# Query phase tail: share of the second-norm applies given to the scalar engine, and issue of the last group's attention transposes

A Trainium2 kernel in raw Bass for eight cores, reviewed for correctness before it was run.

## The reference

~~~python
import numpy as np
import jax
import jax.numpy as jnp
def _softmax(x, axis=-1):
    return jax.nn.softmax(x, axis=axis)
def _gelu(x):
    return jax.nn.gelu(x, approximate=True)
def _silu(x):
    return jax.nn.silu(x)
def _sigmoid(x):
    return jax.nn.sigmoid(x)
def _layernorm(x, axis=-1, eps=1e-5):
    m = jnp.mean(x, axis=axis, keepdims=True)
    v = jnp.var(x, axis=axis, keepdims=True)
    return (x - m) / jnp.sqrt(v + eps)
def _scatter_add(tgt, idx, src, axis=0):
    return tgt.at[idx].add(src)
def _segment_sum(src, seg, n):
    return jax.ops.segment_sum(src, seg, n)
kernel_name = 'mk_seq_preln_d1_jaxref_1024_888129'
def setup_inputs(seed: int = 0):
    np.random.seed(seed)
    _w = jnp.asarray
    def _L0_attn_setup():
        import jax, jax.numpy as jnp
        import numpy as np
        B, N, DIM = (2, 4096, 1024)
        H, DH, F = (16, 64, 256)
        key = jax.random.key(seed)
        ks = jax.random.split(key, 12)
        s = 1.0 / np.sqrt(DIM)
        inp = {'x': jax.random.normal(ks[0], (B, N, DIM), jnp.float32), 'Wq': jax.random.normal(ks[1], (DIM, H * DH), jnp.float32) * s, 'bq': jax.random.normal(ks[2], (H * DH,), jnp.float32) * 0.02, 'Wk': jax.random.normal(ks[3], (DIM, H * DH), jnp.float32) * s, 'bk': jax.random.normal(ks[4], (H * DH,), jnp.float32) * 0.02, 'Wv': jax.random.normal(ks[5], (DIM, H * DH), jnp.float32) * s, 'bv': jax.random.normal(ks[6], (H * DH,), jnp.float32) * 0.02, 'Wproj': jax.random.normal(ks[7], (H * DH, DIM), jnp.float32) * s, 'bproj': jax.random.normal(ks[8], (DIM,), jnp.float32) * 0.02, 'wq_feat': jax.random.normal(ks[9], (DH, F), jnp.float32) / np.sqrt(DH), 'wk_feat': jax.random.normal(ks[10], (DH, F), jnp.float32) / np.sqrt(DH)}
        return inp
    _L0_attn_in = _L0_attn_setup()
    def _L0_ffn_setup():
        import jax, jax.numpy as jnp
        import numpy as np
        D_MODEL = 1024
        D_FF = 4096
        NUM_EXPERTS = 8
        B, N = (16, 1024)
        key = jax.random.key(seed)
        ks = jax.random.split(key, 7)
        s_in = 1.0 / np.sqrt(D_MODEL)
        s_ff = 1.0 / np.sqrt(D_FF)
        return {'x': jax.random.normal(ks[0], (B, N, D_MODEL), dtype=jnp.float32), 'Wr': jax.random.uniform(ks[1], (D_MODEL, NUM_EXPERTS), jnp.float32, -s_in, s_in), 'br': jax.random.uniform(ks[2], (NUM_EXPERTS,), jnp.float32, -s_in, s_in), 'W1': jax.random.uniform(ks[3], (NUM_EXPERTS, D_MODEL, D_FF), jnp.float32, -s_in, s_in), 'b1': jax.random.uniform(ks[4], (NUM_EXPERTS, D_FF), jnp.float32, -s_in, s_in), 'W2': jax.random.uniform(ks[5], (NUM_EXPERTS, D_FF, D_MODEL), jnp.float32, -s_ff, s_ff), 'b2': jax.random.uniform(ks[6], (NUM_EXPERTS, D_MODEL), jnp.float32, -s_ff, s_ff)}
    _L0_ffn_in = _L0_ffn_setup()
    _d = {
        "L0_attn_x": _L0_attn_in["x"],
        "L0_attn_Wq": _L0_attn_in["Wq"],
        "L0_attn_bq": _L0_attn_in["bq"],
        "L0_attn_Wk": _L0_attn_in["Wk"],
        "L0_attn_bk": _L0_attn_in["bk"],
        "L0_attn_Wv": _L0_attn_in["Wv"],
        "L0_attn_bv": _L0_attn_in["bv"],
        "L0_attn_Wproj": _L0_attn_in["Wproj"],
        "L0_attn_bproj": _L0_attn_in["bproj"],
        "L0_attn_wq_feat": _L0_attn_in["wq_feat"],
        "L0_attn_wk_feat": _L0_attn_in["wk_feat"],
        "L0_ffn_Wr": _L0_ffn_in["Wr"],
        "L0_ffn_br": _L0_ffn_in["br"],
        "L0_ffn_W1": _L0_ffn_in["W1"],
        "L0_ffn_b1": _L0_ffn_in["b1"],
        "L0_ffn_W2": _L0_ffn_in["W2"],
        "L0_ffn_b2": _L0_ffn_in["b2"],
    }
    _x0 = _d["L0_attn_x"]
    _d["L0_attn_x"] = jax.random.normal(jax.random.fold_in(jax.random.key(seed), 1), (8, 8192, 1024), dtype=_x0.dtype)
    del _x0
    return _d
def reference(L0_attn_x, L0_attn_Wq, L0_attn_bq, L0_attn_Wk, L0_attn_bk, L0_attn_Wv, L0_attn_bv, L0_attn_Wproj, L0_attn_bproj, L0_attn_wq_feat, L0_attn_wk_feat, L0_ffn_Wr, L0_ffn_br, L0_ffn_W1, L0_ffn_b1, L0_ffn_W2, L0_ffn_b2):
    def _L0_attn_ref(x, Wq, bq, Wk, bk, Wv, bv, Wproj, bproj, wq_feat, wk_feat):
        import jax, jax.numpy as jnp
        import numpy as np
        B, N, DIM = (2, 4096, 1024)
        H, DH, F = (16, 64, 256)
        b, n, _ = x.shape
        q = (x @ Wq + bq).reshape(b, n, H, DH)
        k = (x @ Wk + bk).reshape(b, n, H, DH)
        v = (x @ Wv + bv).reshape(b, n, H, DH)
        q_prime = jnp.exp(jnp.einsum('bnhd,df->bnhf', q, wq_feat))
        k_prime = jnp.exp(jnp.einsum('bnhd,df->bnhf', k, wk_feat))
        k_sum = k_prime.sum(axis=1)
        D_inv = 1.0 / (jnp.einsum('bnhf,bhf->bnh', q_prime, k_sum) + 1e-06)
        context = jnp.einsum('bnhf,bnhd->bhfd', k_prime, v)
        out = jnp.einsum('bnhf,bhfd,bnh->bnhd', q_prime, context, D_inv)
        out = out.reshape(b, n, H * DH)
        return out @ Wproj + bproj
    def _L0_ffn_ref(x, Wr, br, W1, b1, W2, b2):
        import jax, jax.numpy as jnp
        import numpy as np
        D_MODEL = 1024
        D_FF = 4096
        NUM_EXPERTS = 8
        B, N = (16, 1024)
        scores = jnp.einsum('bh,he->be', x.mean(axis=1), Wr) + br
        top1 = jnp.argmax(scores, axis=-1)
        w1 = W1[top1]
        c1 = b1[top1]
        w2 = W2[top1]
        c2 = b2[top1]
        h = jax.nn.relu(jnp.einsum('bnh,bhf->bnf', x, w1) + c1[:, None, :])
        out = jnp.einsum('bnf,bfh->bnh', h, w2) + c2[:, None, :]
        return out
    x = L0_attn_x
    x = x + _L0_attn_ref(_layernorm(x, axis=-1), L0_attn_Wq, L0_attn_bq, L0_attn_Wk, L0_attn_bk, L0_attn_Wv, L0_attn_bv, L0_attn_Wproj, L0_attn_bproj, L0_attn_wq_feat, L0_attn_wk_feat)
    x = x + _L0_ffn_ref(_layernorm(x, axis=-1), L0_ffn_Wr, L0_ffn_br, L0_ffn_W1, L0_ffn_b1, L0_ffn_W2, L0_ffn_b2)
    return x
~~~

## The kernel before

This version passed the check below.

Parts that the change does not touch are left out, as marked.

~~~python
import contextlib
import numpy as np
import ml_dtypes
import concourse.bass as bass
import concourse.mybir as mybir
from concourse.bass_utils import run_bass_kernel_spmd
F32 = mybir.dt.float32
BF16 = mybir.dt.bfloat16
I32 = mybir.dt.int32
AF = mybir.ActivationFunctionType
ALU = mybir.AluOpType
AXX = mybir.AxisListType.X
N_CORES = 8
SEQ = 8192
D = 1024
H = 16
FD = 256
DFF = 4096
NEXP = 8
TG = 512
NG = SEQ // TG
NSUB = SEQ // 128
NU = 8 * NG
TC = 256
NCT = SEQ // TC
LAG_Q = 7
LAG_N = 2
LAG_P = 12
RING = 4
NSLOT = NU + LAG_P + 8
Y_ACT = range(52, 63)
KB = 1024
SMALL0 = 16512
MAIN0 = 20352
MAIN_END = MAIN0 + 204 * KB
W1_BLOCKS = [(0, 1), (1, 2), (2, 3), (3, 4), (4, 6), (6, 8),
             (8, 12), (12, 16), (16, 24), (24, 32)]
W2_BLOCKS = [(0, 8), (8, 18), (18, 25), (25, 32)]
TILES = [(0, 1), (2,)] + [(h, h + 1) for h in range(3, NCT - 1, 2)] + [(NCT - 1,)]
F1_ORDER = [(t, fc) for f0, f1e in W1_BLOCKS for t in range(2) for fc in range(f0, f1e)]
F1_ORDER += [(t, fc) for t in range(2, len(TILES)) for fc in range(32)]
F1_POS = {tf: i for i, tf in enumerate(F1_ORDER)}
F1_DONE = [max(F1_POS[(t, fc)] for fc in range(32)) + 1 for t in range(len(TILES))]
TILE_OF = {h: t for t, hs in enumerate(TILES) for h in hs}
def build_program():
    nc = bass.Bass("TRN2", target_bir_lowering=False)
    x_d = nc.dram_tensor("x", [SEQ, D], F32, kind="ExternalInput")
    wq_d = nc.dram_tensor("wq", [2, 128, 8, 512], F32, kind="ExternalInput")
    wk_d = nc.dram_tensor("wk", [2, 128, 8, 512], F32, kind="ExternalInput")
    wv_d = nc.dram_tensor("wv", [2, 128, 8, 512], F32, kind="ExternalInput")
    wp_d = nc.dram_tensor("wp", [2, 128, 8, 512], F32, kind="ExternalInput")
    bc_d = nc.dram_tensor("bcols", [128, 16], F32, kind="ExternalInput")
    bvr_d = nc.dram_tensor("bvrep", [128, D], F32, kind="ExternalInput")
    bpr_d = nc.dram_tensor("bprep", [128, D], F32, kind="ExternalInput")
    wqf_d = nc.dram_tensor("wqf", [128, FD], F32, kind="ExternalInput")
    wkf_d = nc.dram_tensor("wkf", [128, FD], F32, kind="ExternalInput")
    wr_d = nc.dram_tensor("wr", [128, 512], F32, kind="ExternalInput")
    rc_d = nc.dram_tensor("rconst", [128, 24], F32, kind="ExternalInput")
    w1_d = nc.dram_tensor("w1", [NEXP * 32, 128, D], F32, kind="ExternalInput")
    b1_d = nc.dram_tensor("b1", [NEXP * 32, 128], F32, kind="ExternalInput")
    w2_d = nc.dram_tensor("w2", [NEXP * DFF, D], F32, kind="ExternalInput")
    b2_d = nc.dram_tensor("b2", [NEXP * 32, 32], F32, kind="ExternalInput")
    eye_d = nc.dram_tensor("eyebf", [128, 128], BF16, kind="ExternalInput")
    out_d = nc.dram_tensor("out", [SEQ, D], F32, kind="ExternalOutput")
    x1_scr = nc.dram_tensor("x1scr", [SEQ, D], F32, kind="Internal")
    xn_scr = nc.dram_tensor("xnscr", [NG, 128, 8, TG], BF16, kind="Internal")
    y_scr = nc.dram_tensor("yscr", [SEQ, D], BF16, kind="Internal")
    ctx = contextlib.ExitStack()
    def at(name, shape, dt, off):
        return nc.alloc_sbuf_tensor_at(name, shape, dt, offset=off)
    small_at = [SMALL0]
    def small(name, shape, dt):
        n = 4 * int(np.prod(shape[1:]))
        t = at(name, shape, dt, small_at[0])
        small_at[0] += (n + 31) // 32 * 32
        assert small_at[0] <= MAIN0
        return t
    def main(name, shape, dt, kb):
        return at(name, shape, dt, MAIN0 + int(kb * KB))
    def sem(name):
        return ctx.enter_context(nc.semaphore(name))
    epscol = small("epscol", [128, 1], F32)
    seq128 = small("seq128", [128, 128], F32)
    part = small("part", [128, 1], F32)
    self32 = small("self32", [128, 136], F32)
    selb = small("selb", [128, 136], BF16)
    dsm = small("dsm", [128, 8], F32)
    rec = small("rec", [128, 8], F32)
    rc = small("rconst_s", [128, 24], F32)
    cand = small("cand", [128, 8], F32)
    smax = small("smax", [128, 1], F32)
    eseli = small("eseli", [128, 1], I32)
    b1selT = small("b1selT", [128, 32], F32)
    bcols = small("bcols_s", [128, 16], F32)
    bkc, bqc = bcols[:, 0:8], bcols[:, 8:16]
    warm = small("warm", [128, 1], F32)
    bst = small("bst", [128, 48], F32)
    mv = [small(f"mv{i}", [128, 8], F32) for i in range(2)]
    lnv = [small(f"lnv{i}", [128, 4], F32) for i in range(2)]
    rstd = [small(f"rstd{i}", [128, 4], F32) for i in range(2)]
    bsty = small("bsty", [128, 48], F32)
    mvy = small("mvy", [128, 8], F32)
    lnvy = small("lnvy", [128, 4], F32)
    rstdy = small("rstdy", [128, 4], F32)
    nmy = small("nmy", [128, 4], F32)
    nmry = small("nmry", [128, 4], F32)
    wk = main("wk_s", [128, 2, 8, 512], BF16, 0)
    wv = main("wv_s", [128, 2, 8, 512], BF16, 16)
    wq = main("wq_s", [128, 2, 8, 512], BF16, 32)
    wp = main("wp_s", [128, 2, 8, 512], BF16, 48)
    xnT = [main(f"xnT{i}", [128, 8, TG], BF16, 64 + 8 * i) for i in range(2)]
    kT = main("kT", [128, 8, TG], BF16, 80)
    v = [main(f"v{i}", [128, 4, H, 65], BF16, 88 + 8.125 * i) for i in range(2)]
    kp = [main(f"kp{i}", [128, 2, 1024], BF16, 104.25 + 4 * i) for i in range(2)]
    ctxacc = main("ctxacc", [128, 32, 65], F32, 112.25)
    xa = [main(f"xa{i}", [128, D], F32, 128.25 + 4 * i) for i in range(8)]
    xn = [main(f"xn{i}", [128, 4, D], BF16, 160.25 + 8 * i) for i in range(2)]
    bvrep = main("bvrep_s", [128, D], F32, 176.25)
    attk = [main(f"attk{i}", [128, 4, D], BF16, 8 * i) for i in range(2)]
    yacc = main("yacc", [128, D], F32, 122)
    attT = [main(f"attT{i}", [128, 8, TG], BF16, 16 + 8 * i) for i in range(2)]
    qT = main("qT", [128, 8, TG], BF16, 80)
    xb = [main(f"xb{i}", [128, D], F32, 88 + 4 * i) for i in range(8)]
    wr = main("wr_s", [128, 512], F32, 120)
    qp = [main(f"qp{i}", [128, 2048], BF16, 128.25 + 4 * i) for i in range(RING)]
    y = [main(f"y{i}", [128, D], BF16, 172.25 + 2 * i) for i in range(8)]
    b0 = 188.25
    eye = main("eye", [128, 128], BF16, b0)
    wqf = main("wqf_s", [128, FD], BF16, b0 + 0.25)
    wkf = main("wkf_s", [128, FD], BF16, b0 + 0.75)
    ctxT = main("ctxT", [128, 32, 65], BF16, b0 + 1.25)
    bprep = main("bprep_s", [128, D], F32, b0 + 7.25)
    dsb = main("dsb", [128, TG], F32, b0 + 11.25)
    w1 = main("w1_s", [128, 32, 8, 128], BF16, 0)
    yta = main("yta", [128, 8, 2 * TC], BF16, 64)
    ytb = main("ytb", [128, 8, TC], BF16, 72)
    x1c = [main(f"x1c{i}", [128, D], F32, 76 + 4 * i) for i in range(3)]
    b2rep = main("b2rep", [128, D], F32, 88)
    w2a = main("w2a", [128, 18, D], BF16, 92)
    w2b = main("w2b", [128, 14, D], BF16, 176)
    w2 = [w2a[:, i, :] for i in range(18)] + [w2b[:, i, :] for i in range(14)]
    hb = [main(f"hb{i}", [128, 32, TC], BF16, 128 + 16 * i) for i in range(3)]
    PF = [ctx.enter_context(nc.psum_tensor(f"pf{i}", [128, 1024], F32)) for i in range(2)]
    PK = ctx.enter_context(nc.psum_tensor("pk", [128, 512], F32))
    PV = ctx.enter_context(nc.psum_tensor("pv", [128, 512], F32))
    PN = ctx.enter_context(nc.psum_tensor("pn", [128, 1024], F32))
    PC, PT = PN[:, 0:512], PN[:, 512:1024]
    W_ALT = NU - LAG_P - LAG_Q + 1
    PTb = [b.bitcast(BF16) for b in (PT, PC, PF[1][:, 0:512], PF[1][:, 512:1024])]
    PNv = PN[:, :].rearrange("p (b c) -> p b c", c=512)[:, :, 0:260
                                                        ].rearrange("p b (k d) -> p b k d", d=65)
    PKV = [PK[:, :], PV[:, :]]
    P1 = [PF[0][:, 0:512], PF[0][:, 512:1024], PF[1][:, 0:512], PF[1][:, 512:1024]]
    P2 = [PK[:, :], PV[:, :], PC, PT]
    s_eye = sem("s_eye")
    s_bc = sem("s_bcols")
    s_bv = sem("s_bv")
    s_const = sem("s_const")
    s_wkf = sem("s_wkf")
    s_wqf = sem("s_wqf")
    s_wk = [sem(f"s_wk{i}") for i in range(2)]
    s_wv = [sem(f"s_wv{i}") for i in range(2)]
    s_wq = sem("s_wq")
    s_wp = sem("s_wp")
    s_ms = sem("s_memset")
    s_d = sem("s_dve_chain")
    s_xa = [sem(f"s_xa{i}") for i in range(8)]
    s_va = sem("s_va")
    s_ln = sem("s_ln")
    s_rstd = sem("s_rstd")
    s_aff = sem("s_aff")
    s_tp = sem("s_tp")
    s_tev = sem("s_tev")
    s_xtr = [sem(f"s_xtr{i}") for i in range(2)]
    s_xst = [sem(f"s_xst{i}") for i in range(2)]
    s_kmm = sem("s_kmm")
    s_kev = sem("s_kev")
    s_vmm = sem("s_vmm")
    s_vev = sem("s_vev")
    s_kf = sem("s_kf")
    s_kexp = sem("s_kexp")
    s_ctx = sem("s_ctx")
    s_cev = sem("s_cev")
    s_xnl = [sem(f"s_xnl{i}") for i in range(2)]
    s_qmm = sem("s_qmm")
    s_qev = sem("s_qev")
    s_qf = sem("s_qf")
    s_qexp = sem("s_qexp")
    s_n = sem("s_n")
    s_att = sem("s_att")
    s_atr = [sem(f"s_atr{i}") for i in range(4)]
    s_pr = sem("s_pr")
    s_xb = [sem(f"s_xb{i}") for i in range(8)]
    s_xbp = sem("s_xbp")
    s_x1 = sem("s_x1")
    s_x1st = [sem(f"s_x1st{i}") for i in range(8)]
    s_vy = sem("s_vy")
    s_rstdy = sem("s_rstdy")
    s_yd = sem("s_y_dve")
    s_ya = sem("s_y_act")
    s_nmr = sem("s_nmr")
    s_yacc = sem("s_yacc")
    s_ysm = sem("s_ysm")
    s_wr = sem("s_wr")
    s_yst = [sem(f"s_yst{i}") for i in range(8)]
    s_rdve = sem("s_router_dve")
    s_rpe = sem("s_router_pe")
    s_gb1 = sem("s_gb1")
    s_gb2 = sem("s_gb2")
    s_gw1 = [sem(f"s_gw1_{i}") for i in range(len(W1_BLOCKS))]
    s_gw2 = [sem(f"s_gw2_{i}") for i in range(4)]
    s_yta = sem("s_yta")
    s_ytb = sem("s_ytb")
    s_x1c = [sem(f"s_x1c{i}") for i in range(3)]
    s_f1 = sem("s_f1")
    s_hev = sem("s_hev")
    s_f2 = sem("s_f2")
    s_oc = sem("s_oc")
    s_ost = [sem(f"s_ost{i}") for i in range(3)]
    N_CONST = 2
    def p_bank(w):
        return PK[:, :] if w >= W_ALT and w % 2 == 1 else PV[:, :]
    def wait_y(eng, n):
        if n in Y_ACT:
            eng.wait_ge(s_ya, n - Y_ACT[0] + 1)
        elif n < Y_ACT[0]:
            eng.wait_ge(s_yd, n + 1)
        else:
            eng.wait_ge(s_yd, n + 1 - len(Y_ACT))
    def sp_prog(sp):
        def load_xa(n):
            if n >= 8:
                sp.wait_ge(s_aff, n - 7)
            sp.dma_start(out=xa[n % 8][:, :], in_=x_d[n * 128:(n + 1) * 128, :]
                         ).then_inc(s_xa[n % 8], 16)
        def load_xn(g):
            sp.wait_ge(s_xst[g % 2], 16 * (NG // 2))
            if g < 2:
                sp.wait_ge(s_vmm, 8 * (NG - 1 + g))
            else:
                sp.wait_ge(s_qmm, 8 * (g - 1))
            sp.dma_start(out=xnT[g % 2][:, :, :], in_=xn_scr[g]).then_inc(s_xnl[g % 2], 16)
        sp.dma_start(out=eye[:, :], in_=eye_d[:, :]).then_inc(s_eye, 16)
        for n in range(4):
            load_xa(n)
        sp.dma_start(out=bcols[:, :], in_=bc_d[:, :]).then_inc(s_bc, 16)
        sp.wait_ge(s_wk[0], 16)
        sp.dma_start(out=bvrep[:, :], in_=bvr_d[:, :]).then_inc(s_bv, 16)
        for n in range(4, 8):
            load_xa(n)
        sp.wait_ge(s_wv[1], 16)
        for n in range(8, 16):
            load_xa(n)
        sp.dma_start(out=bprep[:, :], in_=bpr_d[:, :]).then_inc(s_const, 16)
        sp.dma_start(out=rc[:, :], in_=rc_d[:, :]).then_inc(s_const, 16)
        for g in range(NG):
            if 4 <= g + 2 < NG:
                for s in range(4):
                    load_xa(4 * (g + 2) + s)
            if g < 2:
                sp.wait_ge(s_tev, 8 * (g + 1))
            else:
                for s in range(4):
                    sp.wait_ge(s_aff, 4 * g + s + 1)
                    if s == 0:
                        sp.wait_ge(s_kmm, 8 * (g - 1))
                        sp.wait_ge(s_vmm, 8 * (g - 1))
                        sp.wait_ge(s_xst[g % 2], 16 * (g // 2))
                    sp.dma_start_transpose(out=xnT[g % 2][:, :, s * 128:(s + 1) * 128],
                                           in_=xn[g % 2][:, s, :]).then_inc(s_xtr[g % 2], 16)
                sp.wait_ge(s_xtr[g % 2], 64 * (g // 2))
            sp.dma_start(out=xn_scr[g], in_=xnT[g % 2][:, :, :]).then_inc(s_xst[g % 2], 16)
        load_xn(0)
        load_xn(1)
        for u in range(NSLOT + 1):
            if u % 8 == 1 and 2 <= (u + 15) // 8 < NG:
                load_xn((u + 15) // 8)
            if u % 2 == 1 and 0 <= (u - LAG_P + 8) // 2 < NSUB:
                n = (u - LAG_P + 8) // 2
                if n < 8:
                    sp.wait_ge(s_cev, NU)
                    sp.wait_ge(s_qf, 2 * (u - 2))
                else:
                    wait_y(sp, n - 8)
                    sp.wait_ge(s_x1st[n % 8], 16 * (n // 8))
                sp.dma_start(out=xb[n % 8][:, :], in_=x_d[n * 128:(n + 1) * 128, :]
                             ).then_inc(s_xb[n % 8], 16)
            if u >= 10 and (u - 10) % 8 < 4 and (u - 10) // 8 < NG:
                g, s = (u - 10) // 8, (u - 10) % 8
                sp.wait_ge(s_att, 8 * (g + 1))
                if g >= 2:
                    sp.wait_ge(s_pr, 8 * (g - 1))
                sp.dma_start_transpose(out=attT[g % 2][:, :, s * 128:(s + 1) * 128],
                                       in_=attk[g % 2][:, s, :]).then_inc(s_atr[s], 16)
            if u % 2 == 0 and 0 <= (u - LAG_P - 2) // 2 < NSUB:
                n = (u - LAG_P - 2) // 2
                sp.wait_ge(s_x1, 2 * n + 2)
                sp.dma_start(out=x1_scr[n * 128:(n + 1) * 128, :], in_=xb[n % 8][:, :]
                             ).then_inc(s_x1st[n % 8], 16)
            w = u - LAG_P - 6
            if w >= 0 and w % 4 < 2 and w // 4 < NSUB // 2:
                n = 2 * (w // 4) + w % 4
                wait_y(sp, n)
                sp.dma_start(out=y_scr[n * 128:(n + 1) * 128, :], in_=y[n % 8][:, :]
                             ).then_inc(s_yst[n % 8], 16)
            if u == 3:
                sp.wait_ge(s_cev, NU)
                sp.dma_start(out=wr[:, :], in_=wr_d[:, :]).then_inc(s_wr, 16)
            if u in (NU - 9, NU - 8, NU - 1):
                t = (NU - 9, NU - 8, NU - 1).index(u)
                sp.wait_ge(s_qmm, NU if t == 2 else NU - 8)
                load_yt(sp, t, t)
        sp.wait_ge(s_gw1[5], 16)
        for n in range(3):
            load_x1(sp, n)
        for h in range(NCT):
            if h == 0:
                sp.wait_ge(s_f1, F1_DONE[1])
                load_yt(sp, 3, 0)
                load_yt(sp, 4, 1)
                load_yt(sp, NCT - 1, 2)
            elif h == 3 or (h % 2 == 0 and 4 <= h < NCT - 4):
                a = h + 3 - h % 2
                sp.wait_ge(s_f1, F1_DONE[TILE_OF[a] - 1])
                load_yt(sp, a, 0)
                load_yt(sp, a + 1, 1)
            for n in (2 * h, 2 * h + 1):
                sp.wait_ge(s_oc, 2 * n + 2)
                sp.dma_start(out=out_d[n * 128:(n + 1) * 128, :], in_=x1c[n % 3][:, :]
                             ).then_inc(s_ost[n % 3], 16)
                if n + 3 < NSUB:
                    sp.wait_ge(s_ost[n % 3], 16 * (n // 3 + 1))
                    load_x1(sp, n + 3)
        for i in range(3):
            sp.wait_ge(s_ost[i], 16 * len(range(i, NSUB, 3)))
    def load_yt(sp, h, i):
        for n in (2 * h, 2 * h + 1):
            sp.wait_ge(s_yst[n % 8], 16 * (n // 8 + 1))
        if i == 2:
            sp.dma_start_transpose(out=ytb[:, :, :], in_=y_scr[h * TC:(h + 1) * TC, :]
                                   ).then_inc(s_ytb, 16)
        else:
            sp.dma_start_transpose(out=yta[:, :, i * TC:(i + 1) * TC],
                                   in_=y_scr[h * TC:(h + 1) * TC, :]).then_inc(s_yta, 16)
    def load_x1(sp, n):
        sp.wait_ge(s_x1st[n % 8], 16 * (n // 8 + 1))
        sp.dma_start(out=x1c[n % 3][:, :], in_=x1_scr[n * 128:(n + 1) * 128, :]
                     ).then_inc(s_x1c[n % 3], 16)
    def act_prog(act):
        n_ln = [0]
        def rstd_of(s_var, n_var, var, ln, out, s_out):
            act.wait_ge(s_var, n_var)
            act.activation(ln, var, AF.Ln, bias=epscol[:, :], scale=1.0).then_inc(s_ln, 1)
            n_ln[0] += 1
            act.wait_ge(s_ln, n_ln[0])
            act.activation(out, ln, AF.Exp, bias=0.0, scale=-0.5).then_inc(s_out, 1)
        def rstd_0(s):
            rstd_of(s_va, s + 1, mv[0][:, 2 * s + 1:2 * s + 2], lnv[0][:, s:s + 1],
                    rstd[0][:, s:s + 1],
                    s_rstd)
        def rstd_a(g):
            rstd_of(s_va, 4 * (g + 1), mv[g % 2][:, 1:8:2], lnv[g % 2][:, 0:4],
                    rstd[g % 2][:, 0:4], s_rstd)
        def rstd_y(j):
            s = 2 * (j % 2)
            rstd_of(s_vy, 2 * (j + 1), mvy[:, 2 * s + 1:2 * s + 4:2], lnvy[:, s:s + 2],
                    rstdy[:, s:s + 2], s_rstdy)
        def rstd_y1(n):
            s = n % 4
            rstd_of(s_vy, n + 1, mvy[:, 2 * s + 1:2 * s + 2], lnvy[:, s:s + 1],
                    rstdy[:, s:s + 1], s_rstdy)
        def apply_y(n):
            s = n % 4
            c = 2 * (n - Y_ACT[0])
            act.activation(nmy[:, s:s + 1], mvy[:, 2 * s:2 * s + 1], AF.Copy, bias=0.0,
                           scale=-1.0).then_inc(s_nmr, 1)
            act.wait_ge(s_rstdy, n // 2 + 1 + n // (NSUB - 1))
            act.wait_ge(s_nmr, c + 1)
            act.activation(nmry[:, s:s + 1], nmy[:, s:s + 1], AF.Identity, bias=0.0,
                           scale=rstdy[:, s:s + 1]).then_inc(s_nmr, 1)
            act.wait_ge(s_nmr, c + 2)
            act.wait_ge(s_yacc, n - 7)
            act.wait_ge(s_yst[n % 8], 16 * (n // 8))
            act.activation(y[n % 8][:, :], xb[n % 8][:, :], AF.Identity,
                           bias=nmry[:, s:s + 1], scale=rstdy[:, s:s + 1]).then_inc(s_ya, 1)
        def t_ev(g, p):
            n, s, half = 8 * g + p, p // 2, p % 2
            act.wait_ge(s_tp, n + 1)
            act.activation(xnT[g][:, 4 * half:4 * half + 4, s * 128:(s + 1) * 128],
                           PTb[n % 4][:, 0:512].rearrange("p (c t) -> p c t", t=128),
                           AF.Copy).then_inc(s_tev, 1)
        def k_ev(g, p):
            act.wait_ge(s_kmm, 8 * g + p + 1)
            act.activation(kT[:, p, :], PKV[p % 2] if g == 0 else PK[:, :], AF.Identity, bias=bkc[:, p:p + 1], scale=1.0
                           ).then_inc(s_kev, 1)
        def k_exp(g, p):
            n = 8 * g + p
            for par in range(2):
                act.wait_ge(s_kf, 2 * n + par + 1)
                if par == 0 and n >= 2:
                    act.wait_ge(s_ctx, n - 1)
                act.activation(kp[p % 2][:, par, :], PF[par][:, :], AF.Exp).then_inc(s_kexp, 1)
        def q_ev(n):
            act.wait_ge(s_qmm, n + 1)
            act.activation(qT[:, n % 8, :], PK[:, :], AF.Identity,
                           bias=bqc[:, n % 8:n % 8 + 1], scale=1.0).then_inc(s_qev, 1)
        def q_exp(u, fc):
            act.wait_ge(s_qf, 2 * u + fc + 1)
            if fc == 0 and u >= RING:
                act.wait_ge(s_n, u - RING + 1)
            act.activation(qp[u % RING][:, fc * 1024:(fc + 1) * 1024], PF[fc][:, :], AF.Exp
                           ).then_inc(s_qexp, 1)
        act.wait_ge(s_ms, 1)
        act.activation(warm[:, :], epscol[:, :], AF.Ln, bias=epscol[:, :], scale=1.0)
        rstd_0(0)
        for s in range(1, 4):
            rstd_0(s)
            t_ev(0, 2 * s - 2)
            t_ev(0, 2 * s - 1)
        t_ev(0, 6)
        t_ev(0, 7)
        act.wait_ge(s_bc, 16)
        for p in range(8):
            k_ev(0, p)
        for s in range(4):
            rstd_of(s_va, 5 + s, mv[1][:, 2 * s + 1:2 * s + 2], lnv[1][:, s:s + 1],
                    rstd[1][:, s:s + 1], s_rstd)
        for p in range(8):
            t_ev(1, p)
        for g in range(NG):
            for p in range(8):
                if g == 0 and p == 1:
                    rstd_a(2)
                k_exp(g, p)
                if g + 1 < NG:
                    k_ev(g + 1, p)
                elif p >= 1:
                    if p == 1:
                        act.wait_ge(s_const, 16 * N_CONST)
                    q_ev(p - 1)
                if p == 4 and g + 3 < NG:
                    rstd_a(g + 3)
        for u in range(NSLOT + 1):
            if u + LAG_Q < NU:
                q_ev(u + LAG_Q)
            if u < NU:
                q_exp(u, 0)
                q_exp(u, 1)
            w = u - LAG_P - 4
            if w == NU - 4:
                rstd_y1(NSUB - 2)
                apply_y(NSUB - 2)
                rstd_y1(NSUB - 1)
            elif w >= 0 and w % 4 == 0 and w < NU:
                rstd_y(w // 4)
                for n in (w // 2, w // 2 + 1):
                    if n in Y_ACT:
                        apply_y(n)
        act.wait_ge(s_gb1, 16)
        for n, (t, fc) in enumerate(F1_ORDER):
            act.wait_ge(s_f1, n + 1)
            for i, h in enumerate(TILES[t]):
                i_h = act.activation(hb[h % 3][:, fc, :], P1[n % 4][:, i * TC:(i + 1) * TC],
                                     AF.Relu, bias=b1selT[:, fc:fc + 1], scale=1.0)
            i_h.then_inc(s_hev, 1)
    def dve_prog(dve):
        n_d = [0]
        def mark(ins):
            n_d[0] += 1
            ins.then_inc(s_d, 1)
            return n_d[0]
        def stats_a(g, s):
            n = 4 * g + s
            dve.wait_ge(s_xa[n % 8], 16 * (n // 8 + 1))
            b = 12 * s
            dve.bn_stats(bst[:, b:b + 6], xa[n % 8][:, 0:512])
            c = mark(dve.bn_stats(bst[:, b + 6:b + 12], xa[n % 8][:, 512:1024]))
            dve.wait_ge(s_d, c)
            dve.bn_aggr(mv[g % 2][:, 2 * s:2 * s + 2],
                        bst[:, b:b + 12].rearrange("p (a b) -> p a b", b=6)
                        ).then_inc(s_va, 1)
        def apply_a(g, s):
            n = 4 * g + s
            if g < 2:
                dve.wait_ge(s_rstd, 4 * g + s + 1)
            elif s == 0:
                dve.wait_ge(s_rstd, g + 7)
            if g in (2, 3):
                dve.wait_ge(s_tp, 8 * (g - 2) + 2 * s + 2)
            elif g >= 4 and s == 0:
                dve.wait_ge(s_xtr[g % 2], 64 * (g // 2 - 1))
            dve.tensor_scalar(xn[g % 2][:, s, :], xa[n % 8][:, :],
                              mv[g % 2][:, 2 * s:2 * s + 1], rstd[g % 2][:, s:s + 1], ALU.subtract, ALU.mult).then_inc(s_aff, 1)
        def c_acc(g, p):
# ... lines 495 to 499 left out
            else:
                dve.wait_ge(s_cev, 8 * (g - 1) + p + 1)
                if g < NG - 1:
                    dve.tensor_tensor(dst, src, dst, ALU.add).then_inc(s_cev, 1)
                else:
                    dve.tensor_tensor(ctxT[:, 4 * p:4 * p + 4, :], src, dst, ALU.add
                                      ).then_inc(s_cev, 1)
        def v_ev(g, p):
            s, half = p % 4, p // 4
            if g == 0 and p == 0:
                dve.wait_ge(s_bv, 16)
            dve.wait_ge(s_vmm, 8 * g + p + 1)
# ... lines 512 to 516 left out
        def att(n):
# ... lines 518 to 523 left out
            dve.wait_ge(s_d, c)
            if p == 0 and g >= 2:
                for s in range(4):
                    dve.wait_ge(s_atr[s], 16 * (g - 1))
            dve.tensor_tensor(attk[g % 2][:, :, p * 128:(p + 1) * 128]
                              .rearrange("p s (b d) -> p b s d", d=64),
                              PNv[:, :, :, 0:64],
                              rec[:, :].rearrange("p (b k) -> p b k", k=4).unsqueeze(3)
                              .to_broadcast([128, 2, 4, 64]), ALU.mult).then_inc(s_att, 1)
        def x1_ev(w):
            n, half = w // 2, w % 2
            dve.wait_ge(s_pr, w + 1)
            if half == 0:
                dve.wait_ge(s_xbp, n + 1)
            dst = xb[n % 8][:, half * 512:half * 512 + 512]
            dve.tensor_tensor(dst, p_bank(w), dst, ALU.add).then_inc(s_x1, 1)
        def stats_y(w):
# ... lines 541 to 546 left out
            if half == 1:
                dve.wait_ge(s_d, c)
                if n >= 4:
                    dve.wait_ge(s_rstdy, (n - 4) // 2 + 1)
                if n - 4 in Y_ACT:
                    dve.wait_ge(s_nmr, 2 * (n - 4 - Y_ACT[0]) + 1)
                dve.bn_aggr(mvy[:, 2 * s:2 * s + 2],
                            bsty[:, b:b + 12].rearrange("p (a b) -> p a b", b=6)
# ... lines 555 to 586 left out
        for s in range(4):
            stats_a(2, s)
        for g in range(NG):
            for p in range(8):
                if p > 0:
                    c_acc(g, p - 1)
                elif g > 0:
                    c_acc(g - 1, 7)
                if g + 1 < NG:
                    v_ev(g + 1, p)
                if g == 0 and 1 <= p < 5:
                    apply_a(2, p - 1)
                if g + 3 < NG:
                    if p < 4:
                        stats_a(g + 3, p)
                    else:
                        apply_a(g + 3, p - 4)
        for u in range(NSLOT + 1):
            if u == 0:
                c_acc(NG - 1, 7)
            if 0 <= u - LAG_N < NU:
                att(u - LAG_N)
            if 0 <= u - LAG_P < NU:
                x1_ev(u - LAG_P)
                stats_y(u - LAG_P)
            w = u - LAG_P - 5
            if w >= 0 and w % 4 < 2 and w // 4 < NSUB // 2:
                n = 2 * (w // 4) + w % 4
                if n not in Y_ACT:
                    apply_y(n)
        dve.wait_ge(s_wr, 16)
# ... lines 618 to 637 left out
    def pe_prog(pe):
# ... lines 639 to 649 left out
        def k_proj(g, p):
            if p == 0 and g < 2:
                pe.wait_ge(s_tev, 8 * (g + 1))
            elif p == 0:
                pe.wait_ge(s_xtr[g % 2], 64 * (g // 2))
            if g == 0:
                if p >= 2:
                    pe.wait_ge(s_kev, p - 1)
            elif g == 1 and p == 0:
                pe.wait_ge(s_vev, 8)
            else:
                pe.wait_ge(s_kev, 8 * g + p)
            if g == 0 and p % 4 == 0:
                pe.wait_ge(s_wk[p // 4], 16)
            for dc in range(8):
# ... lines 665 to 668 left out
        def v_proj(g, p):
            s, half = p % 4, p // 4
            if g == 0 and s == 0:
                pe.wait_ge(s_wv[half], 16)
            if g == 0 and p < 2:
                pe.wait_ge(s_kev, 7 + p)
            elif g == 0:
                pe.wait_ge(s_vev, p - 1)
            else:
# ... lines 678 to 711 left out
        def q_proj(n):
# ... lines 713 to 715 left out
            if n == 0:
                pe.wait_ge(s_wq, 16)
                pe.wait_ge(s_kev, NU)
            else:
                pe.wait_ge(s_qev, n)
# ... lines 721 to 724 left out
        def q_feat(u):
            pe.wait_ge(s_qev, u + 1)
            for fc in range(2):
                if u >= 1:
                    pe.wait_ge(s_qexp, 2 * u - 1 + fc)
                elif fc == 0:
                    pe.wait_ge(s_kexp, 2 * NU)
                for par in range(2):
                    i_f = pe.matmul(PF[fc][:, par * 512:(par + 1) * 512],
# ... lines 734 to 736 left out
        def num(n):
            p = n % 8
            pe.wait_ge(s_cev, NU)
            if n >= 1:
                pe.wait_ge(s_att, n)
            pe.wait_ge(s_qexp, 2 * n + 2)
            for par in range(2):
# ... lines 744 to 751 left out
        def proj(w):
            g, s, half = w // 8, (w % 8) // 2, w % 2
            if half == 0:
                pe.wait_ge(s_atr[s], 16 * (g + 1))
            if w == 0:
                pe.wait_ge(s_wp, 16)
                pe.wait_ge(s_vev, NU)
            elif w > W_ALT + 1:
                pe.wait_ge(s_x1, w - 1)
            elif w >= W_ALT and w % 2 == 1:
                pe.wait_ge(s_qev, NU)
            else:
                pe.wait_ge(s_x1, w)
            for dc in range(8):
                i_p = pe.matmul(p_bank(w), attT[g % 2][:, dc, s * 128:(s + 1) * 128],
                                wp[:, half, dc, :],
                                start=(dc == 0), stop=(dc == 7))
            i_p.then_inc(s_pr, 1)
        def y_sum0():
            pe.wait_ge(s_yacc, NSUB - 8)
# ... lines 772 to 774 left out
        def y_sum(n):
            if n == NSUB - 8:
                pe.wait_ge(s_ms, 10)
                pe.wait_ge(s_att, NU)
            wait_y(pe, n)
            for half in range(2):
                i_s = pe.matmul(PT, selb[:, 8 - 8 * half:136 - 8 * half],
                                y[n % 8][:, half * 512:half * 512 + 512],
                                start=(n == NSUB - 8 and half == 0),
                                stop=(n == NSUB - 1 and half == 1))
            if n == NSUB - 1:
                i_s.then_inc(s_ysm, 1)
# ... lines 787 to 798 left out
        pe.wait_ge(s_ms, 3)
        for g in range(NG):
            for p in range(8):
                k_feat(g, p)
                if g + 1 < NG:
                    k_proj(g + 1, p)
                elif p >= 1:
                    q_proj(p - 1)
                if p > 0:
                    k_ctx(g, p - 1)
                elif g > 0:
                    k_ctx(g - 1, 7)
                if g + 1 < NG:
                    v_proj(g + 1, p)
        pe.wait_ge(s_wqf, 16)
        for u in range(NSLOT):
            if 0 <= u - LAG_N < NU:
                num(u - LAG_N)
            if 0 <= u - LAG_P < NU:
                proj(u - LAG_P)
            if u + LAG_Q < NU:
                q_proj(u + LAG_Q)
            if u == 0:
                k_ctx(NG - 1, 7)
            if u < NU:
                q_feat(u)
            if u - LAG_P in (NU - 5, NU - 1):
                n = NSUB - 8 if u - LAG_P == NU - 5 else NSUB - 6
                y_sum(n)
                y_sum(n + 1)
# ... lines 829 to 834 left out
        pe.matmul(PF[0][:, 0:8], part[:, 0:1].to_broadcast([128, 128]), rc[:, 16:24],
                  start=False, stop=True).then_inc(s_rpe, 1)
        pe.wait_ge(s_x1, NU)
        for i in range(60):
            pe.matmul(PV[:, 0:128], selb[:, 0:128], selb[:, 8:136], start=True, stop=True)
# ... lines 840 to 856 left out
        for b, (f0, f1e) in enumerate(W1_BLOCKS):
            pe.wait_ge(s_gw1[b], 16)
            for t in range(2):
                if b == 0 and t == 0:
                    pe.wait_ge(s_yta, 32)
                elif b == 0:
                    pe.wait_ge(s_ytb, 16)
                for fc in range(f0, f1e):
                    f1(t, fc)
        pe.wait_ge(s_hev, F1_DONE[0])
        for q, (f0, f1e) in enumerate(W2_BLOCKS):
            pe.wait_ge(s_gw2[q], 16)
            for h in range(2):
                if q == 0 and h == 1:
                    pe.wait_ge(s_hev, F1_DONE[1])
                for k in range(4):
                    f2(h, k, f0, f1e)
        for h in range(2, NCT):
# ... lines 875 to 878 left out
            if h == 2:
                pe.wait_ge(s_oc, 8)
                pe.wait_ge(s_yta, 64)
                for fc in range(32):
                    f1(2, fc)
            if h % 2 == 1 and h + 2 < NCT:
                t = TILE_OF[h + 2]
                if len(TILES[t]) == 2:
# ... lines 887 to 891 left out
    def pool_prog(pool):
# ... lines 893 to 911 left out
        pool.wait_ge(s_const, 16 * N_CONST)
        pool.wait_ge(s_kmm, NU)
        for n in range(NSUB):
            pool.wait_ge(s_xb[n % 8], 16 * (n // 8 + 1))
# ... lines 916 to 950 left out
_NC_CACHE = {}
# ... lines 952 to 1006 left out
~~~

## The change

The scalar engine is busy with query exponentials through slot 127. The change therefore hands the normalised-row applies 52 to 55 back to the vector engine and keeps only 56 to 62 on the scalar engine. It also moves the `attk` to `attT` DMA transposes into a helper, `tr_att`. The four transposes of the last group are issued together at slot `NU + 2`, as soon as its attention output is complete, so that the final projections wait less.

~~~diff
--- before.py
+++ after.py
@@ -27,9 +27,9 @@
 LAG_N = 2
 LAG_P = 12
 RING = 4
 NSLOT = NU + LAG_P + 8
-Y_ACT = range(52, 63)
+Y_ACT = range(56, 63)
 KB = 1024
 SMALL0 = 16512
 MAIN0 = 20352
 MAIN_END = MAIN0 + 204 * KB
@@ -284,15 +284,13 @@
                     wait_y(sp, n - 8)
                     sp.wait_ge(s_x1st[n % 8], 16 * (n // 8))
                 sp.dma_start(out=xb[n % 8][:, :], in_=x_d[n * 128:(n + 1) * 128, :]
                              ).then_inc(s_xb[n % 8], 16)
-            if u >= 10 and (u - 10) % 8 < 4 and (u - 10) // 8 < NG:
-                g, s = (u - 10) // 8, (u - 10) % 8
-                sp.wait_ge(s_att, 8 * (g + 1))
-                if g >= 2:
-                    sp.wait_ge(s_pr, 8 * (g - 1))
-                sp.dma_start_transpose(out=attT[g % 2][:, :, s * 128:(s + 1) * 128],
-                                       in_=attk[g % 2][:, s, :]).then_inc(s_atr[s], 16)
+            if 10 <= u < NU + 2 and (u - 10) % 8 < 4:
+                tr_att(sp, (u - 10) // 8, (u - 10) % 8)
+            elif u == NU + 2:
+                for s in range(4):
+                    tr_att(sp, NG - 1, s)
             if u % 2 == 0 and 0 <= (u - LAG_P - 2) // 2 < NSUB:
                 n = (u - LAG_P - 2) // 2
                 sp.wait_ge(s_x1, 2 * n + 2)
                 sp.dma_start(out=x1_scr[n * 128:(n + 1) * 128, :], in_=xb[n % 8][:, :]
@@ -332,8 +330,14 @@
                     sp.wait_ge(s_ost[n % 3], 16 * (n // 3 + 1))
                     load_x1(sp, n + 3)
         for i in range(3):
             sp.wait_ge(s_ost[i], 16 * len(range(i, NSUB, 3)))
+    def tr_att(sp, g, s):
+        sp.wait_ge(s_att, 8 * (g + 1))
+        if g >= 2:
+            sp.wait_ge(s_pr, 8 * (g - 1))
+        sp.dma_start_transpose(out=attT[g % 2][:, :, s * 128:(s + 1) * 128],
+                               in_=attk[g % 2][:, s, :]).then_inc(s_atr[s], 16)
     def load_yt(sp, h, i):
         for n in (2 * h, 2 * h + 1):
             sp.wait_ge(s_yst[n % 8], 16 * (n // 8 + 1))
         if i == 2:
~~~

## The check

The check is the build for the chip, then a run in the instruction-level simulator with its race detector on. The run must end, and the outputs must be finite and agree with the reference within bounds. The ways it can end:

A. it passes
B. a data race: two accesses to the same memory (SBUF, PSUM or DRAM) that nothing orders, a PSUM bank conflict among them
C. a semaphore race: a wait that different increments can meet, or an increment or clear that is not ordered with a wait and can change what the wait sees
D. deadlock or hang: instructions wait on each other for ever, whether the build finds the cycle, the simulator stops, or the run times out
E. NaN or inf turns up in an output or on the way
F. wrong values: finite, but they differ from the reference by more than the check allows
G. a read of memory that was never written or still holds another tile's data, or an access out of bounds
H. the build refuses the kernel: no space, an operand or instruction that the hardware rules do not allow, or a check of the builder such as low-precision accumulation
I. the chip stops the program with an error

## The review, before the run

Constants: NG = 16, NU = 128, NSUB = 64, LAG_P = 12, NSLOT = 148.

**Y_ACT = 56..62, counts.**
- The vector engine applies 0..55 and 63, so `s_yd` ends at 57. `wait_y(63)` asks for 63 + 1 - 7 = 57. `wait_y(52..55)` asks for 53..56. `s_ya` ends at 7.
- ACT takes pairs at w = 112, 116 and 120, and 62 at w = NU - 4. The range starts on an even row, and no row is skipped or done twice.
- `s_nmr` ends at 14. `stats_y` for rows 60..63 waits for 1, 3, 5, 7, which are the `nmy` reads of rows 56..59.

**Buffers of rows 52..55.**
- `mvy`: apply 52 runs at DVE slot 121, and the overwriting statistics of row 56 at slot 125 on the same engine, where `bn_aggr` stands behind `dve.wait_ge(s_d, c)` for a `bn_stats` later than apply 52.
- `rstdy`: the rewrite for 56/57 waits for `s_vy` 58, which DVE produces at slot 127, after its applies of 52 and 53.
- `y`: row 60 on ACT waits for `s_yacc` 53 and `s_yst[4]` 112.
- `xb`: loads 60..63 wait through `wait_y(sp, n - 8)`.
- Rows 52..55 now follow the lag pattern of rows below 52. The unshown apply and Pool bodies are assumed to follow `Y_ACT` and `wait_y`.

**Deadlock.** At SP slot 130 the old code already waited for `s_att` 128 before its first transpose. The helper's other waits are the same, so no new blocking edge appears. SP's y stores at slots 122, 123, 126 and 127 need DVE slots 121, 122, 125 and 126, which need only earlier SP slots.

**attT and attk data.** Group 15 writes `attT[1]`, last read by proj 104..111 and covered by `s_pr >= 112`. `attk[1]` is complete at `s_att >= 128`. All transposes stay on the SP stream. Bounds, shapes and numerics are unchanged.

**The semaphores `s_atr[s]`.** This place deserves the least trust. Each gets 16 per group, and proj waits with `pe.wait_ge(s_atr[s], 16 * (g + 1))`. That wait is unambiguous only if group g's transpose has landed before group g+1's with the same s is issued. `tr_att` waits for `s_att` and `s_pr`, never for `s_atr`, so this order must come indirectly.

In the old code, s = 3 of group 15 went out at SP slot 133. Slot 132 had stored x1 row 59 after `sp.wait_ge(s_x1, 2 * n + 2)` = 120. That implies proj(119), hence proj(118), hence PE's wait `s_atr[3] >= 240`. Group 14's transpose had therefore landed.

In the new code it goes out at slot 130, before that slot's x1 store. What SP then knows:
- Slot 128 waited for `s_x1 >= 116`, so proj(115) is done.
- `s_att >= 128` comes from `att(127)` at DVE slot 129, ahead of x1_ev(117). Before it, x1_ev(116) implies proj(116).
- `att(127)` needs num(127), which PE issues at slot 129 before proj(117).
- `s_pr >= 112` implies proj(111).
- `att(120)` waited only for `s_atr[s] >= 224`, which is group 13.

So s = 0, 1, 2 are covered by proj(112), proj(114) and proj(116). For s = 3 the first consumer is proj(118), at PE slot 130, and nothing above implies it. Group 14's transpose (SP slot 125) and group 15's can both be in flight on `s_atr[3]`. From 224, PE's wait for 240 can be met by increments of either.

The Trainium skill's "DMA: Bandwidth & Descriptors" says that two DMAs in flight sharing a semaphore can let such a wait pass early, and that one queue does not order their completion. PE could then read `attT[0]` for s = 3 before it has landed. In simulated time the older transpose is five slots ahead, so values would probably be right; a detector that reasons by ordering should still object. The rest of the program keeps one group's transfers per semaphore before a partial count is waited on.

Chances: A 17%, B 6%, C 70%, D 3%, E 0.5%, F 1.5%, G 1%, H 0.5%, I 0.5%.

Forecast: C

## The result

The version failed with a semaphore race.

~~~text
SemaphoreRace: SP (I-1116) increments semaphore 151:s_atr3 from 240 to 256 and is not ordered after PE (I-20200)'s wait for it >= 240, which can be met by SP (I-1086) (incremented it to 240) and also by this update: on hardware the wait may pass after either.
~~~

## The repair

A later version passed the same check. Against the failing version:

~~~diff
--- before.py
+++ after.py
@@ -327,20 +327,20 @@
                 sp.dma_start(out=out_d[n * 128:(n + 1) * 128, :], in_=x1c[n % 3][:, :]
                              ).then_inc(s_ost[n % 3], 16)
                 if n + 3 < NSUB:
                     sp.wait_ge(s_ost[n % 3], 16 * (n // 3 + 1))
                     load_x1(sp, n + 3)
         for i in range(3):
             sp.wait_ge(s_ost[i], 16 * len(range(i, NSUB, 3)))
     def tr_att(sp, g, s):
         sp.wait_ge(s_att, 8 * (g + 1))
-        if g >= 2:
-            sp.wait_ge(s_pr, 8 * (g - 1))
+        if g >= 1:
+            sp.wait_ge(s_pr, 8 * (g - 1) + 2 * s + 1)
         sp.dma_start_transpose(out=attT[g % 2][:, :, s * 128:(s + 1) * 128],
                                in_=attk[g % 2][:, s, :]).then_inc(s_atr[s], 16)
     def load_yt(sp, h, i):
         for n in (2 * h, 2 * h + 1):
             sp.wait_ge(s_yst[n % 8], 16 * (n // 8 + 1))
         if i == 2:
             sp.dma_start_transpose(out=ytb[:, :, :], in_=y_scr[h * TC:(h + 1) * TC, :]
                                    ).then_inc(s_ytb, 16)
         else:
@@ -455,18 +455,20 @@
                 rstd_y1(NSUB - 2)
                 apply_y(NSUB - 2)
                 rstd_y1(NSUB - 1)
             elif w >= 0 and w % 4 == 0 and w < NU:
                 rstd_y(w // 4)
                 for n in (w // 2, w // 2 + 1):
                     if n in Y_ACT:
                         apply_y(n)
         act.wait_ge(s_gb1, 16)
+        for i in range(2):
+            act.wait_ge(s_yst[i], 16 * (NSUB // 8))
         for n, (t, fc) in enumerate(F1_ORDER):
             act.wait_ge(s_f1, n + 1)
             for i, h in enumerate(TILES[t]):
                 i_h = act.activation(hb[h % 3][:, fc, :], P1[n % 4][:, i * TC:(i + 1) * TC],
                                      AF.Relu, bias=b1selT[:, fc:fc + 1], scale=1.0)
             i_h.then_inc(s_hev, 1)
     def dve_prog(dve):
         n_d = [0]
         def mark(ins):
~~~

## Which parts matter

Each of these was run through the same check:

- only the part of the repair at lines 336 to 337 (from `if g >= 2:`) of the failing version: failed with a data race ("RaceCondition: Single-core race (core 0) / WRITE(hb2_137) without proper synchronization with prior op READ(y1_113) that updates s_yst1 to 128, but this WRITE only waited on s_yst1 >= 112. The prior op is SDMA packets on HWDGE queue of SP (qSPDynamicHW) engines 0,1,2,3,4,5,6,7,8,9,10,11,12,13,14,15 (#405 on engine 0). / Prior Instruction I-1129 :  SP DMACopy out=[dt.bfloat16@yscr_set+7471104:[[1024, 128], [1, 1024]]] in=[dt.bfloat16@y1_113_set:[[1024, 128], [1, 1024]]] queue=qSPDynamicHW mode=Copy oob_is_err=True cce_op=AluOpType.bypass single_packet=Fal")
- only the part of the repair at lines 464 to 464 (from `for n, (t, fc) in enumerate(F1_ORDER):`) of the failing version: failed with a semaphore race, as before

## Why

`s_atr[3]` gets 16 per group, so group 14's transpose is the 15th increment and takes it to 240. Group 15's takes it from 240 to 256, which is the update in the message. The PE wait for 240 is `pe.wait_ge(s_atr[s], 16 * (g + 1))` with g = 14, s = 3, in `proj(118)`.

The message asks that group 15's transpose be ordered after PE has passed the wait for 240. `tr_att` waits for `s_att` and for `s_pr >= 8 * (g - 1)`, which is 112 here and proves only `proj(111)`.

Before the change the order was indirect:
- The s = 3 transpose went out at SP slot 133.
- At slot 132 the x1 store of row 59 had waited for `s_x1 >= 120`.
- That needs `proj(119)`, which follows `proj(118)` on PE.

The change issues all four transposes at slot 130, ahead of that slot's own x1 store. Beyond that `s_pr` bound, the furthest that SP's waits then reach is `s_x1 >= 116` from slot 128, and `s_att >= 128`. `att(127)` follows `x1_ev(116)` on the vector engine, so this reaches `proj(116)`. The first consumers for s = 0, 1, 2 are `proj(112)`, `proj(114)` and `proj(116)`, which are covered. `proj(118)` is not, hence the report on `s_atr3`.

**First part of the repair.** `sp.wait_ge(s_pr, 8 * (g - 1) + 2 * s + 1)` asks for 119 at g = 15, s = 3. That means `proj(118)` has finished and its wait for 240 is behind it. It adds real order, so it is a cure. It also contains the old bound for reuse of `attT`. The second part alone still fails with the semaphore race, so this line is needed. `g >= 1` extends the rule to group 1, where no run shows a fault.

**Second part of the repair.** The first part alone exposes a data race between `hb2` and `y1`. `hb[2]` lies at 160 to 176 KB and `y[1]` at 174.25 to 176.25 KB, so its columns fc = 28 to 31 overlap `y[1]`. The `yscr` offset 7471104 is 57 * 131072, so the unfinished read is the store of row 57, issued at SP slot 131.

The scalar engine's only wait on that semaphore is in `apply_y(57)`, for 16 * 7 = 112. The store raises it to 128. The added `act.wait_ge(s_yst[i], 16 * (NSUB // 8))` waits for 128 on both slots that `hb[2]` overlaps. This is also a true order.

The version before passed without these waits. The likely reason is that the s = 2 and s = 3 transposes at slots 132 and 133 followed row 57's store on the same queue, and `proj` waited for them. By the Trainium skill's "DMA: Bandwidth & Descriptors", a later descriptor's completion on an engine's queue means an earlier one has finished reading.

Moving the transposes to slot 130 put them ahead of the stores of rows 56 and 57. Row 56's store (slot 130) is still followed by the load of `xb` row 63 at slot 131, which Pool waits for. In the code shown, row 57's store has no such follower. This fits the tool naming `y1`, but that the detector credits queue order is inferred.

The narrower `Y_ACT` touches neither chain: row 57 belongs to the scalar engine in both versions. The failing version with the old `Y_ACT`, and the repair with only `s_yst[1]` waited for, are not run.

## On a chip

Harm is possible but depends on timing: the Trainium skill's "DMA: Bandwidth & Descriptors" reports stale data on trn2 when two DMAs in flight share a semaphore, and here `proj(118)` could read `attT[0]` before its s = 3 block has landed. The code issues the older transpose five slots earlier (125 against 130), so it would probably have landed. The second race could corrupt row 57 in `y_scr`, though the overlapping `hb[2]` writes come well after that store is issued; no chip run is shown for either.

## The review in hindsight

The forecast was right, down to the semaphore, its index and the wait's value of 240. The deciding step was to ask what orders `proj(118)` before the new issue point. It listed what SP knows at slot 130 and found that "nothing above implies it", where the old slot 132 had supplied `s_x1 >= 120`.

There is one real gap. The review asked what the moved transposes used to wait for, but not which earlier DMAs had been ordered through the completion of the moved transposes. Its check of `y` stopped at row 60 and at `Y_ACT`, and its check of buffers around the moved DMAs stopped at `attT` and `attk`.

The offsets show that `hb[2]` covers `y[0]` and most of `y[1]`. The only wait by ACT on `s_yst[1]` for the last trip is for 112, while row 57's store ends at 128. Following that store down the SP stream would have shown that the transposes behind it had gone, and would have given reason to suspect a data race behind the semaphore race.

## What to carry to other kernels

When DMAs that count on a shared semaphore are issued earlier, find for each one the wait on the previous count and name the instruction that proves this wait has passed; an order that came from a neighbouring slot's wait can disappear with the move. Waiting for the first consumer's own completion count makes that order explicit. Then look the other way: list the DMAs the moved ones used to follow in the queue, and check that each buffer those read has a direct completion wait before it is overwritten. Curing the first report can uncover a second race, as the partial run here did.
